# A change to a kernel

A Trainium2 kernel in raw Bass. Each change is traced through the code before it is run; then its result is given, and at the end why.

## The inputs

From the reference program:

~~~python
kernel_name = 'mk_gnn_preln_d4_gnn_r32_743ca8'
~~~

The reference program's inputs, by name, type and shape:

~~~text
x: float32 [625, 512]
src: int32 [20000]
dst: int32 [20000]
edge_type_10: int32 [20000]
edge_weight: float32 [20000]
node_vec1: float32 [625, 1]
L0_gnn_W1: float32 [512, 512]
L0_gnn_b1: float32 [512]
L0_gnn_W2: float32 [512, 512]
L0_gnn_b2: float32 [512]
L1_gnn_W1: float32 [512, 64]
L1_gnn_b1: float32 [64]
L1_gnn_W2: float32 [64, 512]
L1_gnn_b2: float32 [512]
L2_gnn_f_w1: float32 [64, 16]
L2_gnn_f_b1: float32 [16]
L2_gnn_f_w2: float32 [16, 16]
L2_gnn_f_b2: float32 [16]
L2_gnn_s1_w: float32 [4, 16, 512]
L2_gnn_s1_b: float32 [4, 512]
L2_gnn_b1_w: float32 [4, 16, 512]
L2_gnn_b1_b: float32 [4, 512]
L2_gnn_wq: float32 [4, 512, 512]
L2_gnn_bq: float32 [4, 512]
L2_gnn_wk: float32 [4, 512, 512]
L2_gnn_bk: float32 [4, 512]
L2_gnn_wv: float32 [4, 512, 512]
L2_gnn_bv: float32 [4, 512]
L2_gnn_wo: float32 [4, 512, 512]
L2_gnn_bo: float32 [4, 512]
L2_gnn_s2_w: float32 [4, 16, 512]
L2_gnn_s2_b: float32 [4, 512]
L2_gnn_b2_w: float32 [4, 16, 512]
L2_gnn_b2_b: float32 [4, 512]
L2_gnn_m_w1: float32 [4, 512, 512]
L2_gnn_m_b1: float32 [4, 512]
L2_gnn_m_w2: float32 [4, 512, 512]
L2_gnn_m_b2: float32 [4, 512]
L3_gnn_Wq: float32 [2, 512, 512]
L3_gnn_bq: float32 [2, 512]
L3_gnn_Wk: float32 [2, 512, 512]
L3_gnn_bk: float32 [2, 512]
L3_gnn_Wv: float32 [2, 512, 512]
L3_gnn_bv: float32 [2, 512]
L3_gnn_Ws: float32 [2, 512, 512]
L3_gnn_bs: float32 [2, 512]
L3_gnn_W1: float32 [512, 1024]
L3_gnn_b1: float32 [1024]
L3_gnn_W2: float32 [1024, 512]
L3_gnn_b2: float32 [512]
L3_gnn_ln_g: float32 [512]
L3_gnn_ln_b: float32 [512]
~~~

## The kernel

This version passes the check below. Parts that the changes do not touch are left out, as marked.

~~~python
from contextlib import ExitStack
import concourse.bass as bass
import numpy as np
from concourse import mybir
FP32, F32R = mybir.dt.float32, mybir.dt.float32r
BF16, FP16, I32, I16 = mybir.dt.bfloat16, mybir.dt.float16, mybir.dt.int32, mybir.dt.int16
ALU = mybir.AluOpType
ACT = mybir.ActivationFunctionType
N, D, E = 625, 512, 20000
TILES, R = 5, 125
C = D // 128
H2 = 314
# ... lines 13 to 24 left out
ET = E // R
CHUNKS = 5
CT = ET // CHUNKS
PACK = float(1 << 12)
# ... lines 29 to 37 left out
        self.before = list(counts)
# ... lines 39 to 103 left out
lo:t3_1 lo:t3_2 lo:t3_4 lo:t3_3 lo:pv2 lo:pv3 res:o0 st:o0 scl:n2_0 shift:n2_0 res:o1 st:o1 scl:n2_1 res:o2
st:o2 lo:a2_0 shift:n2_1 res:o3 scl:n2_2 shift:n2_2 st:o3 lo:a2_1 scl:n2_3 shift:n2_3 lo:a2_2 res:o4 st:o4
scl:n2_4 shift:n2_4 lo:a2_3 lo:a2_4 lo:f1 lo:f0 lo:f2 lo:f3 res:p0 st:p0 res:p1 st:p1 scl:n1_0 res:p2
shift:n1_0 st:p2 res:p3 lo:a1_0 scl:n1_1 shift:n1_1 st:p3 res:p4 scl:n1_2 shift:n1_2 lo:a1_1 vb:v0 st:p4
# ... lines 108 to 119 left out
spo0 scale:s0_0 ws2 scale:s0_1 spo1 scale:s0_2 spo2 scale:s0_3 scale:s0_4 row1:0 scale:s1_0 row1:1 scale:s1_1
row1:2 row1:3 scale:s1_2 scale:s1_3 row1:4 scale:s1_4 scale:s2_0 scale:s2_1 scale:s2_2 scale:s2_3 spp0
scale:s2_4 spf0 spp1 scale:s3_0 scale:s3_1 scale:s3_2 scale:s3_3 scale:s3_4 spo3 rstd:n2_0 spf1 spp2 rstd:n2_1
rstd:n2_2 spf2 spf3 rstd:n2_3 spp3 row2:0 rstd:n2_4 spv0 row2:1 row2:2 spv1 ws3 spv2 row2:3 rstd:n1_0
rstd:n1_1 spq0 spv3 row2:4 rstd:n1_2 spq1 spq2 rstd:n1_3 rstd:n1_4 spk0 spk1 spq3 spk2 spk3
# ... lines 125 to 157 left out
spw0 spw1 scale:s0_0 scale:s0_1 spw2 scale:s0_2 spw3 scale:s0_3 scale:s0_4 scale:s1_0 scale:s1_1 scale:s1_2
scale:s1_3 scale:s1_4 scale:s2_0 scale:s2_1 scale:s2_2 scale:s2_3 scale:s2_4 scale:s3_0 scale:s3_1 scale:s3_2
scale:s3_3 scale:s3_4 scale:s4_0 scale:s4_1 scale:s4_2 scale:s4_3 scale:s4_4 spq0 spq1 scale:s5_0 scale:s5_1
scale:s5_2 scale:s5_3 spk0 spk1 scale:s5_4 scale:s6_0 spv0 spv1 scale:s6_1 scale:s6_2 scale:s6_3 scale:s6_4
scale:s7_0 scale:s7_1 scale:s7_2 scale:s7_3 scale:s7_4 spv2 spv3 spq2 spq3 spk2 spk3
# ... lines 163 to 169 left out
def build(nc, a, out):
    sizes = dict(res=10240, mask=12576, w0=16384, w1=16384, w2=16384, yt=20480, qk=20096, v=20480,
# ... lines 172 to 193 left out
    res = sb("res", "res", [R, TILES, D])
# ... lines 195 to 203 left out
    rstd = small("rstd", [R, TILES])
    nmr = small("nmr", [R, TILES])
# ... lines 206 to 277 left out
    def split_weights(pool, steps, slot, split_sem, pieces=range(C), cols=D):
        for kk in pieces:
# ... lines 280 to 283 left out
            pool.tensor_tensor(w[slot][1][:, kk, 0:cols], w_raw[slot][:, kk, 0:cols],
                               w[slot][0][:, kk, 0:cols].bitcast(FP32), ALU.subtract).then_inc(split_sem, 1)
    def dve_stats(dve, steps, t, source, stats_done):
        steps.done(dve.bn_stats(stats[:, t, :], source))
        steps.wait(dve)
        own(dve)
        dve.bn_aggr(mv[:, t, :], stats[:, t, :]).then_inc(stats_done, 1)
    def pool_rstd(pool, steps, t, rstd_done):
        own(pool)
        steps.done(pool.tensor_scalar(rstd[:, t:t + 1], mv[:, t, 1:2], EPS, 1.0, ALU.add, ALU.mult))
        steps.wait(pool)
        steps.done(pool.tensor_tensor(rstd[:, t:t + 1], rstd[:, t:t + 1], neg_half[:, :], ALU.pow))
        steps.wait(pool)
        own(pool)
        pool.tensor_scalar(nmr[:, t:t + 1], mv[:, t, 0:1], rstd[:, t:t + 1], -1.0, ALU.mult,
                           ALU.mult).then_inc(rstd_done, 1)
    def act_hi(act, jobs, name, it, out_ap, in_ap, hi_done, bias=0.0):
        jobs.wait_filled(act, name, it)
        act.activation(out_ap, in_ap, ACT.Identity, bias=bias).then_inc(hi_done, 1)
# ... lines 303 to 316 left out
    def dve_scores(dve, jobs, u, it, scale):
# ... lines 318 to 321 left out
        dve.tensor_tensor_reduce(out=halves(prob[:, u % RING_P, :]), in0=wide(s, 0, R),
                                 in1=halves(mask[:, u % TILES, :]), scale=-scale, scalar=1e20, op0=ALU.add,
                                 op1=ALU.min, accum_out=low[:, o:o + 1]).then_inc(jobs.drained[s], 1)
    def act_exp(act, jobs, u, it, exp_done):
        jobs.wait_drained(act, f"s{u // TILES}_{u % TILES}", it)
        o = u % SMALL_RING
        act.activation(prob[:, u % RING_P, :], prob[:, u % RING_P, :], ACT.Exp, bias=low[:, o:o + 1], scale=-1.0,
# ... lines 329 to 347 left out
                           ALU.mult).then_inc(scaled, 1)
    def pt_view(part, t):
        return pt[part][:, :, t_slice(t)]
    cnt = sb("cnt", "p", [R, TILES, W])
    cnt_i = cnt[:].bitcast(I32)
    ids = [sb(n, "rows", [R, ET], I32, skip) for n, skip in (("dst_i", 0), ("src_i", 640))]
    dstf = sb("dstf", "rows", [R, ET], FP32, 1280)
    srcf = sb("srcf", "rows", [R, ET], FP32, 1920)
    srcm = sb("srcm", "rows", [R, ET], FP32, 2560)
    srcv = sb("srcv", "rows", [R, ET], FP32, 3200)
    upper = sb("upper", "rows", [R, ET], FP32, 3840)
    node = sb("node", "qk", [R, W], FP16)
    OH = 8
    oh_d = sb("oh_d", "qk", [R, OH, W], BF16, 1280)
    oh_s = sb("oh_s", "qk", [R, OH, H2], BF16, 1280 + OH * W * 2)
    OHA = (1, 3, 5, 7)
    nsrcm = sb("nsrcm", "rows", [R, ET], FP32, 4480)
    nsrcv = sb("nsrcv", "rows", [R, ET], FP32, 5120)
    away = sb("away", "qk", [R, len(OHA), H2], BF16, 1280 + OH * W * 2 + OH * H2 * 2)
    offset = sb("offset", "pt", [R, 1])
    above = sb("above", "ot", [R, TILES, H2], I16)
    below = sb("below", "ot", [R, TILES, H2], I16, 3200)
    sums = sb("sums", "ot", [R, TILES, W], I16, 6400)
    diagonal_ones = sb("diagonal_ones", "ot", [R, R], I16, 12800)
    above_last = sb("above_last", "ot", [R, TILES, H2], I32, 13056)
    h_pair = pair("h", "yt", [R, TILES, D])
    bi = pair("bi", "pt", [R, TILES, W])
    b2row = sb("b2row", "cond", [R, D])
    w_l1 = [t[:].rearrange("p c n -> p (c n)") for t in (w_raw[2], w[2][0], w[2][1])]
    one_row = sb("one_row", "v", [1, D], FP32, TILES * D * 4 + 3 * W * 4)
    CONST = TILES * D * 4 + 3 * W * 4 + D * 4
    f_w1 = sb("f_w1", "v", [64, COND], FP32, CONST)
    f_w2 = sb("f_w2", "v", [COND + 1, 128], FP32, CONST + 64)
    f_b1 = sb("f_b1", "v", [COND, 1], FP32, CONST + 576)
    freq = sb("freq", "v", [64, 1], FP32, CONST + 592)
    quarter = sb("quarter", "v", [64, 1], FP32, CONST + 608)
    shift = sb("shift", "v", [64, 1], FP32, CONST + 624)
    noise = sb("noise", "res", [64, W])
    angle = sb("angle", "res", [64, W])
    phase = sb("phase", "res", [64, W], FP32, W * 4)
    turns = sb("turns", "res", [64, W], I32, 2 * W * 4)
    emb = sb("emb", "res", [64, W], FP32, 2 * W * 4)
    pre = sb("pre", "res", [COND, W])
    sig = sb("sig", "res", [COND, W], FP32, W * 4)
    act1 = sb("act1", "res", [32, W], FP32, 3 * W * 4)
    def bank(n, cols=H2):
        return ps[n // 2][0:R, 512 * (n % 2):512 * (n % 2) + cols]
    s_ids, s_x0, s_node, s_idf = sem("ids_loaded"), sem("x_loaded"), sem("node_made"), sem("ids_ready")
    s_wl = [sem(f"w{n}_loaded") for n in range(3)]
    s_small = sem("columns_loaded")
    s_oh, s_oha, s_away, s_ohu = sem("onehots_ready"), sem("onehots_of_act_ready"), sem("distances"), sem("onehots_used")
    s_cf = sem("counts_filled")
    s_last, s_fa, s_fd = sem("last_counts_added"), sem("counts_above_as_floats"), sem("counts_below_ready")
    s_above, s_below = sem("counts_above"), sem("counts_below")
    s_added, s_ident = sem("counts_added"), sem("identity_made")
    s_st0, s_rs0, s_hn0, s_hh, s_hl = sem("a_stats"), sem("a_rstd"), sem("a_norm"), sem("a_hhi"), sem("a_hlo")
    s_k, s_fw, s_row1, s_wl1 = sem("constants_and_pads"), sem("c_weights_ready"), sem("b2row_loaded"), sem("l1_w_loaded")
    s_noise, s_wszero, s_wsz = sem("c_noise_loaded"), sem("ws_zeroed"), sem("ws_constant_rows")
# ... lines 406 to 411 stand in the diff
        sp.dma_start(x[:], a["x"].rearrange("(t p) f -> p t f", p=R)).then_inc(s_x0, 16)
        sp.wait_ge(s_x0, 16)
        for n, name in enumerate(("L0_gnn_W1", "L0_gnn_W2")):
            sp.dma_start(w_raw[n][:], a[name].rearrange("(c p) n -> p c n", p=128)).then_inc(s_wl[n], 16)
        with nc.allow_non_contiguous_dma("bias columns"):
            for dst, name, pat in ((b0c, "L0_gnn_b1", 1), (bq2, "L2_gnn_bq", 2), (bk2, "L2_gnn_bk", 2),
                                   (bm2, "L2_gnn_m_b1", 2), (bq3, "L3_gnn_bq", 2), (bk3, "L3_gnn_bk", 2),
                                   (bs3, "L3_gnn_bs", 2), (b1c3, "L3_gnn_b1", 1)):
                src = a[name] if pat == 1 else a[name].rearrange("b n -> (b n)")
                sp.dma_start(dst[:], src.rearrange("(c p) -> p c", p=128)).then_inc(s_small, 16)
            sp.dma_start(b1c[:], a["L1_gnn_b1"].rearrange("(n a) -> n a", a=1)).then_inc(s_small, 16)
            sp.dma_start(f_b1[:], a["L2_gnn_f_b1"].rearrange("(n a) -> n a", a=1)).then_inc(s_fw, 16)
        sp.dma_start(b2row[:], row(a["L0_gnn_b2"])).then_inc(s_row1, 16)
        sp.dma_start(f_w1[:], a["L2_gnn_f_w1"]).then_inc(s_fw, 16)
        sp.dma_start(w_l1[0][:, 0:4 * HID].rearrange("p (c n) -> p c n", c=C),
                     a["L1_gnn_W1"].rearrange("(c p) n -> p c n", p=128)).then_inc(s_wl1, 16)
        sp.dma_start(w_l1[0][0:HID, 4 * HID:4 * HID + D], a["L1_gnn_W2"]).then_inc(s_wl1, 16)
        sp.dma_start(w_l1[0][HID:HID + 1, 4 * HID:4 * HID + D],
                     a["L1_gnn_b2"].rearrange("(a n) -> a n", a=1)).then_inc(s_wl1, 16)
        sp.wait_ge(s_k, 2)
        for quad in range(4):
            cols = slice(32 * quad, 32 * quad + COND)
            sp.dma_start(f_w2[0:COND, cols], a["L2_gnn_f_w2"]).then_inc(s_fw, 16)
            sp.dma_start(f_w2[COND:COND + 1, cols], a["L2_gnn_f_b2"].rearrange("(a n) -> a n", a=1)).then_inc(s_fw, 16)
            sp.dma_start(f_w2[COND:COND + 1, 32 * quad + COND:32 * quad + COND + 2],
                         one_row[:, 0:2]).then_inc(s_fw, 16)
        sp.wait_ge(s_wszero, 1)
        for quad in range(4):
            sp.dma_start(ws_raw[32 * quad + COND + 1:32 * quad + COND + 2, 0, :], one_row[:]).then_inc(s_wsz, 16)
    def count_pool(pool):
        steps = Steps(s_pa)
        pool.iota(node[:], [[1, W]], base=0, channel_multiplier=0,
                  allow_small_or_imprecise_dtypes=True).then_inc(s_node, 1)
        steps.done(pool.memset(ident[:], 0.0))
        steps.wait(pool)
        steps.done(pool.affine_select(out=ident[:], in_=ident[:], compare_op=ALU.not_equal, fill=1.0, base=0,
                                      pattern=[[-1, 128]], channel_multiplier=1))
        steps.done(pool.memset(neg_half[:], -0.5))
        steps.done(pool.memset(offset[:], -0.49))
        steps.done(pool.memset(neg_one[:], -1.0))
        steps.done(pool.memset(one[:], 1.0))
# ... lines 453 to 461 stand in the diff
        for quad in range(2):
            part = slice(32 * quad, 32 * quad + 32)
            steps.done(pool.iota(freq[part, :], [[0, 1]], base=1, channel_multiplier=1,
                                 allow_small_or_imprecise_dtypes=True))
            steps.done(pool.memset(quarter[part, :], 0.25 * quad))
            steps.done(pool.memset(shift[part, :], float(np.pi / 2) * quad))
            steps.wait(pool)
        pool.tensor_scalar(freq[:], freq[:], float(np.float32(2 * np.pi / 16)), 1.0, ALU.mult,
                           ALU.mult).then_inc(s_k, 1)
# ... lines 471 to 480 stand in the diff
            pool.tensor_tensor(cnt_i[:, m, H2:W], cnt_i[:, m, H2:W], above_last[:, m, :], ALU.add).then_inc(s_last, 1)
        pool.wait_ge(s_hl, TILES)
        pool.memset(act1[:], 1.0).then_inc(s_k, 1)
        pool.memset(noise[:, N:W], 0.0).then_inc(s_k, 1)
    def count_dve(dve):
        steps = Steps(s_va)
        dve.wait_ge(s_ids, 32)
        dve.tensor_copy(dstf[:], ids[0][:]).then_inc(s_idf, 1)
        steps.done(dve.tensor_copy(srcf[:], ids[1][:]))
        steps.wait(dve)
        steps.done(dve.tensor_scalar(upper[:], srcf[:], float(H2), None, ALU.is_ge))
        steps.wait(dve)
        dve.tensor_scalar(srcv[:], upper[:], PACK - 1, 1.0, ALU.mult, ALU.add).then_inc(s_idf, 1)
        dve.scalar_tensor_tensor(out=srcm[:], in0=upper[:], scalar=-float(H2), in1=srcf[:], op0=ALU.mult,
                                 op1=ALU.add).then_inc(s_idf, 1)
        dve.wait_ge(s_idf, 3)
        dve.tensor_scalar(nsrcm[:], srcm[:], -1.0, None, ALU.mult).then_inc(s_idf, 1)
        dve.tensor_scalar(nsrcv[:], srcv[:], -1.0, None, ALU.mult).then_inc(s_idf, 1)
        dve.wait_ge(s_node, 1)
        def onehots(tile, o, first):
            if not first:
                dve.wait_ge(s_ohu, tile - OH + 1)
            dve.tensor_scalar(oh_d[:, o, :], node[:], dstf[:, bass.ds(tile, 1)], None,
                              ALU.is_equal).then_inc(s_oh, 1)
            if o not in OHA:
                dve.tensor_scalar(oh_s[:, o, :], node[:, 0:H2], srcm[:, bass.ds(tile, 1)],
                                  srcv[:, bass.ds(tile, 1)], ALU.is_equal, ALU.mult).then_inc(s_oh, 1)
        def unpack(c, m):
            n = c * TILES + m
            dve.wait_ge(s_above, n + 1)
            high, lower = (sums[:, m, H2:W], sums[:, m, 0:H2]) if c == 0 else (above[:, m, :], below[:, m, :])
            if c == CHUNKS - 1:
                high = above_last[:, m, :]
            dve.scalar_tensor_tensor(out=lower, in0=high, scalar=-PACK, in1=bank(n % 8), op0=ALU.mult,
                                     op1=ALU.add).then_inc(s_below, 1)
        def add(c):
            dve.wait_ge(s_below, (c + 1) * TILES)
            if c == 0:
                dve.wait_ge(s_ident, 1)
                steps.done(dve.tensor_copy(diagonal_ones[:], ident[0:R, 0:R]))
                steps.wait(dve)
                for m in range(TILES):
                    here = sums[:, m, t_slice(m)]
                    ins = dve.tensor_tensor(here, here, diagonal_ones[:], ALU.add)
            else:
                dve.wait_ge(s_added, c)
                steps.done(dve.tensor_tensor(sums[:, :, 0:H2], sums[:, :, 0:H2], below[:], ALU.add))
# ... lines 528 to 533 stand in the diff
                if c > 0 and o == TILES - 1:
                    for m in range(TILES):
# ... lines 536 to 554 stand in the diff
                unpack(CHUNKS - 1, m)
            if m > 0:
                dve.wait_ge(s_below, (CHUNKS - 1) * TILES + m)
                dve.tensor_tensor(cnt[:, m - 1, 0:H2], sums[:, m - 1, 0:H2], below[:, m - 1, :],
                                  ALU.add).then_inc(s_fd, 1)
    def count_act(act):
        act.wait_ge(s_idf, 5)
        act.wait_ge(s_node, 1)
        def move(c):
            for m in range(TILES):
                n = c * TILES + m
                act.wait_ge(s_cf, n + 1 if c == CHUNKS - 1 else (c + 1) * TILES)
                if c > 1:
                    act.wait_ge(s_added, c)
                high = above[:, m, :] if c else sums[:, m, H2:W]
                if c == CHUNKS - 1:
                    high = above_last[:, m, :]
                act.activation(high, bank(n % 8), ACT.Identity, bias=offset[:, 0:1],
                               scale=1 / PACK).then_inc(s_above, 1)
        def onehots(c, j, first=False, which=range(len(OHA))):
            for n in which:
                o = OHA[n]
                tile, nth = j * OH + (c * CT + o), j * len(OHA) + (c * (CT // OH) * len(OHA) + n)
                if not first:
                    act.wait_ge(s_oha, nth - len(OHA) + 1)
                act.activation(away[:, n, :], node[:, 0:H2], ACT.Abs,
                               bias=nsrcm[:, bass.ds(tile, 1)]).then_inc(s_away, 1)
                act.wait_ge(s_away, nth + 1)
                if not first:
                    act.wait_ge(s_ohu, tile - OH + 1)
                act.activation(oh_s[:, o, :], away[:, n, :], ACT.Relu, bias=srcv[:, bass.ds(tile, 1)],
                               scale=nsrcv[:, bass.ds(tile, 1)]).then_inc(s_oha, 1)
        for c in range(CHUNKS):
            onehots(c, 0, c == 0, range(2))
            if c > 0:
# ... lines 590 to 607 stand in the diff
            act.activation(cnt[:, m, H2:W], cnt_i[:, m, H2:W], ACT.Copy).then_inc(s_fa, 1)
    def count_pe(pe):
        before = [sum(1 if p in OHA else 2 for p in range(o + 1)) for o in range(OH)]
        by_act = [sum(p in OHA for p in range(o + 1)) for o in range(OH)]
        GROUPS = CT // OH
        def ready(c, j, o):
            pe.wait_ge(s_oh, j * before[-1] + (c * GROUPS * before[-1] + before[o]))
            if by_act[o]:
                pe.wait_ge(s_oha, j * by_act[-1] + (c * GROUPS * by_act[-1] + by_act[o]))
        def count(c, o, m, start=False, stop=False):
            return pe.matmul(bank((c * TILES + m) % 8), oh_d[:, o, t_slice(m)], oh_s[:, o, :], start=start, stop=stop)
        def edge_tile(c, j, o, stop=False):
            ready(c, j, o)
            for m in range(TILES):
                ins = count(c, o, m, stop=stop)
            ins.then_inc(s_ohu, 1)
        for c in range(CHUNKS):
            FREE = range(3) if c else range(TILES)
            for o in range(2):
                ready(c, 0, o)
                for m in FREE:
                    ins = count(c, o, m, start=o == 0)
            if c > 0:
                pe.wait_ge(s_below, (c + 1) * TILES - 8)
                for o in range(2):
                    for m in range(3, TILES):
                        ins = count(c, o, m, start=o == 0)
            ins.then_inc(s_ohu, 2)
            for o in range(2, OH):
                edge_tile(c, 0, o)
            with pe.Fori(1, GROUPS - 1) as j:
                for o in range(OH):
                    edge_tile(c, j, o)
            if c < CHUNKS - 1:
                for o in range(OH):
                    edge_tile(c, GROUPS - 1, o, o == OH - 1)
                pe.wait_ge(s_ohu, (c + 1) * CT)
                pe.sem_inc(s_cf, TILES)
            else:
                for m in range(TILES):
                    for o in range(OH):
                        if m == 0:
                            ready(c, GROUPS - 1, o)
                        ins = count(c, o, m, stop=o == OH - 1)
                    ins.then_inc(s_cf, 1)
    ai_hi = sb("ai_hi", "ot", [R, TILES, W], F32R)
    ai_lo = sb("ai_lo", "ot", [R, 3, W], F32R, TILES * W * 4)
    ai_lo2 = sb("ai_lo2", "v", [R, 2, W], F32R, TILES * D * 4)
    def ai(part, t):
        return ai_hi[:, t, :] if part == 0 else ai_lo[:, t, :] if t < 3 else ai_lo2[:, t - 3, :]
    agg = pair("agg", "qk", [128, C, W])
    ft = pair("ft", "yt", [128, C, W])
    scratch = [sb("scratch0", "v", [R, W], FP32, TILES * D * 4 + 2 * W * 4), sb("scratch1", "rows", [R, W])]
    ht1 = pair("ht1", "qk", [128, C, W])
    ONES = HID + 1
    EARLY, LATE = TILES - 1, N - 256
    r_t = sb("r_t", "pt", [HID, W], FP32, TILES * W * 4)
    r_nat = [sb(f"r_nat_{p}", "pt", [R, TILES, ONES], F32R, (TILES + 1 + n) * W * 4) for n, p in enumerate(("hi", "lo"))]
# ... lines 666 to 672 left out
    entry_names = [r_jobs.get(n, n) for n in begun([n for n in ENTRY_PE if n not in ("ga.1", "ga.2")])]
# ... lines 674 to 698 left out
    def split_ws(pool, steps):
# ... lines 700 to 702 left out
        steps.done(pool.tensor_tensor(ws[64:128], ws_raw[64:128], ws[64:128].bitcast(FP32), ALU.subtract))
# ... lines 704 to 707 left out
    def entry_sp(sp):
        load_ws(sp, 1, 0)
        sp.wait_ge(s_hl, TILES)
# ... lines 711 to 725 left out
    def entry_pool(pool, first):
        steps = Steps(s_p1)
        def split(part_in, high, lower, done):
# ... lines 729 to 731 left out
            pool.tensor_tensor(lower, part_in, high.bitcast(FP32), ALU.subtract).then_inc(done, 1)
        for op in ENTRY_POOL:
# ... lines 734 to 740 left out
            elif kind[:2] == "xb":
                if t == 0:
                    pool.wait_ge(s_row1, 16)
                    pool.wait_ge(s_hn0, TILES)
                pool.tensor_tensor(x[:, t, :], x[:, t, :], b2row[:], ALU.add).then_inc(s_xb1, 1)
            elif kind[:2] == "dg":
                entry.wait_drained(pool, f"b{t}")
                diagonal = mask[:, t, t_slice(t)]
                pool.tensor_tensor(diagonal, diagonal, ident[0:R, 0:R], ALU.subtract).then_inc(s_dg, 1)
# ... lines 750 to 768 left out
            elif kind == "rd":
                pool.wait_ge(s_st1, (TILES if name[0] == "p" else 0) + t + 1)
                pool_rstd(pool, steps, t, s_rs1)
            elif kind == "rd2":
                pool.wait_ge(s_sq, t + 1)
                own(pool)
                mean, variance = mv[:, t, 0:1], rstd[:, t:t + 1]
# ... lines 776 to 779 left out
                steps.done(pool.tensor_tensor(nmr[:, t:t + 1], mean, mean, ALU.mult))
                steps.wait(pool)
                steps.done(pool.tensor_tensor(variance, variance, nmr[:, t:t + 1], ALU.subtract))
# ... lines 783 to 788 left out
    def entry_act(act):
        steps = Steps(s_as)
        def hi(out_ap, in_ap):
            act.activation(out_ap, in_ap, ACT.Copy).then_inc(s_h1, 1)
        def five(ap, t):
            return ap[:, t, 0:N].rearrange("p (a b) -> p a b", a=TILES)
        for op in ENTRY_ACT:
# ... lines 796 to 800 left out
            elif kind == "mk":
                s = entry.at[name][0]
                act.wait_ge(s_l1, e_lo1.index(name) + 1)
                act.activation(five(mask, t), blocks(s, TILES, R), ACT.Copy).then_inc(entry.drained[s], 1)
# ... lines 805 to 810 left out
            elif kind == "pre":
                s = entry.wait_filled(act, "c1")
                act.activation(halves(pre[:]), wide(s, 0, COND), ACT.Identity,
                               bias=f_b1[:, 0:1]).then_inc(entry.drained[s], 1)
            elif kind == "exp":
                entry.wait_drained(act, "c1")
                act.activation(sig[:], pre[:], ACT.Exp, scale=-1.0).then_inc(s_cond, 1)
            elif kind[:2] == "mx":
# ... lines 819 to 822 left out
                steps.done(act.activation(logs, counts, ACT.Relu, bias=neg_one[:, 0:1]))
                steps.done(act.activation(counts, counts, ACT.Relu, bias=far[:, 0:1], scale=NOEDGE))
                steps.wait(act)
                act.activation(logs, logs, ACT.Ln, bias=one[:, 0:1]).then_inc(s_mx, 1)
            elif kind == "hi" and name[0] == "f":
# ... lines 828 to 830 left out
                steps.done(act.activation(wide(s), wide(s), ACT.Relu, bias=b0c[:, t:t + 1]))
                steps.wait(act)
                hi(halves(ft[0][:, t, :]), wide(s))
            elif kind == "hc":
                s = entry.wait_filled(act, "c2")
                act.wait_ge(s_xb1, TILES)
                act.activation(halves(cond[:]), wide(s), ACT.Copy).then_inc(s_cond, 1)
            elif kind == "nm":
                act.wait_ge(s_rs1, (TILES if name[0] == "p" else 0) + t + 1)
                sums = dict(accum_out=total[:, t:t + 1]) if name[0] == "p" else {}
                act.activation(res[:, t, :], x[:, t, :], ACT.Relu, bias=nmr[:, t:t + 1], scale=rstd[:, t:t + 1],
                               **sums).then_inc(s_hn1, 1)
            elif kind == "sq":
                act.wait_ge(s_hn1, TILES + t + 1)
                act.activation(y1[:], res[:, t, :], ACT.Square, accum_out=squares[:, t:t + 1]).then_inc(s_sq, 1)
# ... lines 846 to 848 left out
            elif kind == "rl":
                s = entry.at["r"][0]
                if name == "A":
                    act.wait_ge(s_rt, 1)
                    act.activation(r_t[:, 0:EARLY * R], ps[s][0:HID, 0:EARLY * R], ACT.Relu, bias=b1c[:, 0:1]).then_inc(s_rt, 1)
                else:
                    entry.wait_filled(act, "r")
                    act.activation(r_t[:, EARLY * R:N], ps[s][0:HID, 512 + EARLY * R - LATE:512 + N - LATE], ACT.Relu,
                                   bias=b1c[:, 0:1]).then_inc(entry.drained[s], 1)
# ... lines 858 to 874 left out
            elif kind[:2] == "tm":
                s = entry.wait_filled(act, f"m{t}")
                act.activation(five(mask3, t), blocks(s, TILES, R), ACT.Copy,
                               scale=SCALE3 / SCALE2).then_inc(entry.drained[s], 1)
# ... lines 879 to 885 left out
    def entry_dve(dve, first):
        steps = Steps(s_v1)
        def five(ap, t):
            return ap[:, t, 0:N].rearrange("p (a b) -> p a b", a=TILES)
        def lo(name, out_ap, in_ap, hi_ap, done):
            dve.wait_ge(s_h1, e_hi.index(name) + 1)
            dve.tensor_tensor(out_ap, in_ap, hi_ap.bitcast(FP32), ALU.subtract).then_inc(done, 1)
        for op in ENTRY_DVE:
# ... lines 894 to 924 left out
            elif kind[:2] == "mf":
                dve.wait_ge(s_mx, t + 1)
                dve.scalar_tensor_tensor(out=mask[:, t, :], in0=scratch[t % 2][:], scalar=SCALE2, in1=mask[:, t, :],
                                         op0=ALU.mult, op1=ALU.subtract).then_inc(s_m, 1)
            elif kind == "lo" and name[0] == "f":
                lo(name, halves(ft[1][:, t, :]), wide(s), halves(ft[0][:, t, :]), entry.drained[s])
            elif kind == "lc":
                s = entry.at["c2"][0]
                dve.wait_ge(s_cond, 5)
                steps.done(dve.tensor_tensor(halves(cond[32:64, :]), wide(s, 32, 64),
                                             halves(cond[32:64, :].bitcast(FP32)), ALU.subtract))
                steps.wait(dve)
                dve.tensor_tensor(halves(cond[96:128, :]), wide(s, 96, 128), halves(cond[96:128, :].bitcast(FP32)),
                                  ALU.subtract).then_inc(entry.drained[s], 1)
# ... lines 939 to 943 left out
            elif kind == "st":
                entry.wait_drained(dve, name)
                dve_stats(dve, steps, t, x[:, t, :], s_st1)
# ... lines 947 to 970 left out
    def entry_pe(pe, modulation, norm_transposes, v_tile):
# ... lines 972 to 998 left out
        for op in ENTRY_PE:
            name, _, piece = op.partition(".")
            kind, parts = name[0], (int(piece),) if piece else (0, 1)
# ... lines 1002 to 1016 left out
            elif kind == "g" and name != "ga":
                if t == 0 and 0 in parts:
                    pe.wait_ge(s_hl, TILES)
                for half in parts:
                    pe_wide(pe, entry, name, 0, lambda i, kk: h_pair[i][:, kk, t * 128:(t + 1) * 128],
# ... lines 1022 to 1053 left out
            elif kind == "y":
                pe.wait_ge(s_hn1, t + 1)
                pe_transposes(pe, entry, name, 0, lambda b: res[:, t, b * 128:(b + 1) * 128], C, R, 128)
# ... lines 1057 to 1164 left out
    def body(eng, run):
        with eng.Fori(0, BLOCKS - 1) as it:
# ... lines 1167 to 1207 left out
    def pool_rstd_only(pool, steps, count, t):
        pool.wait_ge(s_st, count + (t + 1))
        own(pool)
        steps.done(pool.tensor_scalar(rstd[:, t:t + 1], mv[:, t, 1:2], EPS, 1.0, ALU.add, ALU.mult))
        steps.wait(pool)
        own(pool)
        pool.tensor_tensor(rstd[:, t:t + 1], rstd[:, t:t + 1], neg_half[:, :], ALU.pow).then_inc(s_rs, 1)
    def middle_pool(pool):
# ... lines 1216 to 1218 left out
        def weights(steps, n, it, loads, pieces=range(C)):
# ... lines 1220 to 1222 left out
        def run(it, jobs, at, more):
            steps = loop if more else last
            steps.body(it if more else 0)
            def add_row(n, t, done):
                pool.wait_ge(s_rows[n], it * 16 + 16)
                pool.tensor_tensor(res[:, t, :], res[:, t, :], rows[n][:], ALU.add).then_inc(done, 1)
            for op in LOOP_POOL:
# ... lines 1230 to 1232 left out
                if kind == "scale":
# ... lines 1234 to 1239 left out
                elif kind == "rstd":
# ... lines 1241 to 1253 left out
            else:
                pool.wait_ge(s_x, 16)
                for t in range(TILES):
                    pool.wait_ge(s_xb2, it * TILES + t + 1)
                    pool.tensor_tensor(res[:, t, :], res[:, t, :], xe[:, t, :], ALU.add).then_inc(s_xin, 1)
# ... lines 1259 to 1261 left out
                for t in range(TILES):
                    pool.wait_ge(s_st, norm_count(1, BLOCKS) + t + 1)
                    pool_rstd(pool, steps, t, s_rs)
# ... lines 1265 to 1270 left out
    def add_residual(dve, jobs, at, name, t):
        s = jobs.wait_filled(dve, name, at)
        dve.tensor_tensor(res[:, t, :], ps[s][0:R, 0:D], res[:, t, :], ALU.add).then_inc(jobs.drained[s], 1)
    def scale_part(dve, jobs, at, name, t, count, s_y):
# ... lines 1275 to 1278 left out
        s_y.done(dve.scalar_tensor_tensor(out=y0[:, t % 2, :], in0=res[:, t, :], scalar=mv[:, t, 0:1], in1=ps[s][0:R, 0:D],
                                          op0=ALU.subtract, op1=ALU.mult))
    def shift_part(dve, jobs, at, name, t, count, s_y):
# ... lines 1282 to 1286 left out
        dve.scalar_tensor_tensor(out=y2[:, t % 2, :], in0=y0[:, t % 2, :], scalar=rstd[:, t:t + 1], in1=ps[s][0:R, D:2 * D],
                                 op0=ALU.mult, op1=ALU.add).then_inc(jobs.drained[s], 1)
    def norm_lo(dve, jobs, at, name, t, count):
        dve.wait_ge(s_hi, count)
        s = jobs.at[name][0]
        dve.tensor_tensor(yt[1][:, :, t_slice(t)], blocks(s, C), yt[0][:, :, t_slice(t)].bitcast(FP32),
                          ALU.subtract).then_inc(jobs.drained[s], 1)
    def e_lo(dve, t):
        dve.wait_ge(s_eh, t + 1)
        s = last_jobs.at[f"e{t}"][0]
        dve.tensor_tensor(yt[1][:, :, t_slice(t)], blocks(s, C), yt[0][:, :, t_slice(t)].bitcast(FP32),
                          ALU.subtract).then_inc(last_jobs.drained[s], 1)
# ... lines 1299 to 1304 left out
    def v_lo3(dve, layer, t):
        dve.wait_ge(s_vh3, layer * TILES + t + 1)
        dve.tensor_tensor(vs_lo(t), by_head(xn[:, t % 2, :]), vs_hi(t).bitcast(FP32),
                          ALU.subtract).then_inc(s_vd3, 1)
# ... lines 1309 to 1314 left out
    def v_lo(dve, block, t):
        dve.wait_ge(s_vh, block * TILES + t + 1)
        dve.tensor_tensor(v[1][:, t, :], vtmp[:, t % 2, :], v[0][:, t, :].bitcast(FP32),
                          ALU.subtract).then_inc(s_vd, 1)
    def middle_dve(dve):
# ... lines 1320 to 1324 left out
        def run(it, jobs, at, more):
# ... lines 1326 to 1330 left out
            for op in LOOP_DVE:
# ... lines 1332 to 1335 left out
                if kind == "sc":
# ... lines 1337 to 1340 left out
                    dve.tensor_tensor_reduce(out=halves(prob[:, u % RING_P, :]), in0=wide(s, 0, R),
                                             in1=halves(mask[:, u % TILES, :]), scale=-1 / SCALE2, scalar=1e20,
# ... lines 1343 to 1346 left out
                elif kind == "lo" and name[0] == "t":
                    s = wait_hi(name)
                    dve.tensor_tensor(pt_view(1, t), blocks(s, TILES, R), pt_view(0, t).bitcast(FP32),
                                      ALU.subtract).then_inc(jobs.drained[s], 1)
                elif kind == "lo" and name[0] in "qk":
                    s = wait_hi(name)
                    buf, bias = (q, bq2) if name[0] == "q" else (k, bk2)
                    dve.scalar_tensor_tensor(out=halves(buf[t % 2][1][:]), in0=wide(s),
                                             scalar=bias[:, bass.ds(it * C + t, 1)],
                                             in1=halves(buf[t % 2][0][:]).bitcast(FP32), op0=ALU.add,
                                             op1=ALU.subtract).then_inc(jobs.drained[s], 1)
                elif kind == "lo" and name[0] == "p":
                    s = wait_hi(name)
                    dve.tensor_tensor(halves(ot[1][:, t, :]), wide(s), halves(ot[0][:, t, :]).bitcast(FP32),
                                      ALU.subtract).then_inc(jobs.drained[s], 1)
                elif kind == "lo" and name[0] == "a":
                    norm_lo(dve, jobs, at, name, t, hi_count(name, it))
                elif kind == "lo":
                    s = jobs.at[name][0]
                    dve.wait_ge(s_fh, it * C + f_order.index(name) + 1)
                    dve.tensor_tensor(halves(ht[1][:, t, :]), wide(s), halves(ht[0][:, t, :]).bitcast(FP32),
                                      ALU.subtract).then_inc(jobs.drained[s], 1)
# ... lines 1369 to 1372 left out
                elif kind == "res":
# ... lines 1374 to 1378 left out
                elif kind == "st":
                    jobs.wait_drained(dve, name, at)
                    dve_stats(dve, steps, t, res[:, t, :], s_st)
# ... lines 1382 to 1389 left out
            if not more:
                for name in ended(last_steps[last_steps.index("p0.0"):]):
                    t = int(name[1])
                    if name[0] == "p":
# ... lines 1394 to 1396 left out
                        dve_stats(dve, steps, t, res[:, t, :], s_st)
                    elif name[0] == "e":
                        e_lo(dve, t)
                        dve.wait_ge(s_hn, t + 1)
                        dve.tensor_tensor(res[:, t, :], res[:, t, :], xe[:, t, :], ALU.add).then_inc(s_sum, 1)
# ... lines 1402 to 1409 left out
    def v_hi3(act, jobs, layer, t):
        jobs.wait_drained(act, f"v{t}")
        act.activation(vs_hi(t), by_head(xn[:, t % 2, :]), ACT.Copy).then_inc(s_vh3, 1)
    def v_hi(act, jobs, at, block, t):
# ... lines 1414 to 1416 left out
        act.activation(v[0][:, t, :], vtmp[:, t % 2, :], ACT.Copy).then_inc(s_vh, 1)
    def middle_act(act):
        entry_act(act)
        def run(it, jobs, at, more):
            for op in LOOP_ACT:
# ... lines 1422 to 1425 left out
                if kind == "exp":
# ... lines 1427 to 1429 left out
                    act.activation(prob[:, u % RING_P, :], prob[:, u % RING_P, :], ACT.Exp, bias=low[:, o:o + 1],
                                   scale=-1.0, accum_out=denom[:, o:o + 1]).then_inc(s_ex, 1)
                elif kind == "relu":
                    jobs.wait_filled(act, name, at)
                    act.activation(wide(s), wide(s), ACT.Relu, bias=bm2[:, bass.ds(it * C + t, 1)]).then_inc(s_fr, 1)
                elif kind == "vh":
                    v_hi(act, jobs, at, it + 1, t)
                elif name[0] == "f":
                    act.wait_ge(s_fr, it * C + f_order.index(name) + 1)
                    act.activation(halves(ht[0][:, t, :]), wide(s), ACT.Copy).then_inc(s_fh, 1)
                elif name[0] in "qk":
                    buf, bias = (q, bq2) if name[0] == "q" else (k, bk2)
                    act_hi(act, jobs, name, at, halves(buf[t % 2][0][:]), wide(s), s_hi, bias[:, bass.ds(it * C + t, 1)])
# ... lines 1443 to 1449 left out
        for name in ("N0", "N1", "e0", "N2", "e1", "N3", "e2", "N4", "e3", "v0", "e4", "v1", "v2", "v3", "v4"):
            t = int(name[1])
            if name[0] == "N":
                act.wait_ge(s_rs, norm_count(1, BLOCKS) + t + 1)
                act.activation(xe[:, t, :], res[:, t, :], ACT.Relu, bias=nmr[:, t:t + 1],
                               scale=rstd[:, t:t + 1]).then_inc(s_hn, 1)
            elif name[0] == "e":
                s = last_jobs.wait_filled(act, name)
                act.activation(enc[:, :, t_slice(t)], blocks(s, C), ACT.Copy).then_inc(s_enc, 1)
                act.activation(yt[0][:, :, t_slice(t)], blocks(s, C), ACT.Copy).then_inc(s_eh, 1)
            else:
                v_hi3(act, last_jobs, 0, t)
    def middle_pe(pe):
# ... lines 1463 to 1506 left out
        def run(it, jobs, at, more):
            for name in loop_steps if more else last_steps:
                name, _, piece = name.partition(".")
                kind, parts = name[0], (int(piece),) if piece else (0, 1)
# ... lines 1511 to 1604 left out
    left = LAYER_POOL[LAYER_POOL.index(f"scale:s{HEADS3 - 1}_{TILES - 1}") + 1:]
    left.sort(key=lambda op: "qkv".index(op[2]))
    def layers_pool(pool):
        steps = Steps(s_pt)
        for it in range(LAYERS):
            for op in LAYER_POOL:
                if it + 1 == LAYERS and op in left:
                    continue
                if op[:5] == "scale":
# ... lines 1614 to 1623 left out
    def layers_dve(dve):
        steps = Steps(s_vt)
        for it, jobs in enumerate(layer_jobs):
            def wait_hi(name):
                dve.wait_ge(s_hi3, it * len(hi_order3) + hi_order3.index(name) + 1)
            for op in LAYER_DVE:
# ... lines 1630 to 1637 left out
                elif kind == "lo" and name[0] == "t":
                    wait_hi(name)
                    t, s = int(name[3]), jobs.at[name][0]
                    dve.tensor_tensor(pt_view(1, t), blocks(s, TILES, R), pt_view(0, t).bitcast(FP32),
                                      ALU.subtract).then_inc(jobs.drained[s], 1)
                elif kind == "lo":
# ... lines 1644 to 1647 left out
                    if name[0] == "q":
                        high, lower, l0, bias = qd[c % 2][odd], ql[c % 2][odd], p0, bq3
                    else:
                        high, lower, l0, bias = kd[c % 2][odd], kd[c % 2][odd], 64 - p0, bk3
                    dve.scalar_tensor_tensor(out=halves(lower[l0:l0 + 64, :]), in0=wide(s, p0, p1),
                                             scalar=bias[p0:p1, b:b + 1], in1=halves(high[p0:p1, :]).bitcast(FP32),
                                             op0=ALU.add, op1=ALU.subtract).then_inc(jobs.drained[s] if odd else s_even, 1)
# ... lines 1655 to 1673 left out
                elif kind == "xl":
                    c = int(name)
                    dve.wait_ge(s_xh, it * C + c + 1)
                    dve.tensor_tensor(yt[1][:, c, :], acc[:, c, :], yt[0][:, c, :].bitcast(FP32),
                                      ALU.subtract).then_inc(s_xt, 1)
# ... lines 1679 to 1682 left out
    def layers_act(act):
        for it, jobs in enumerate(layer_jobs):
            for op in LAYER_ACT:
# ... lines 1686 to 1692 left out
                elif kind == "hi":
                    c, odd = int(name[1]), int(name[2] == "o")
                    p0, p1 = 64 * odd, 64 * odd + 64
                    buf, bias = (qd, bq3) if name[0] == "q" else (kd, bk3)
                    act_hi(act, jobs, name[:2], 0, halves(buf[c % 2][odd][p0:p1, :]), wide(jobs.at[name[:2]][0], p0, p1),
                           s_hi3, bias[p0:p1, it * C + c:it * C + c + 1])
                elif kind == "du":
# ... lines 1700 to 1702 left out
                    act.activation(high[64 - 64 * odd:128 - 64 * odd, :], high[64 * odd:64 * odd + 64, :].bitcast(FP32),
                                   ACT.Copy).then_inc(s_du, 1)
                elif it + 1 == LAYERS:
                    continue
                elif kind == "xh":
# ... lines 1708 to 1712 left out
                    act.activation(yt[0][:, c, :], acc[:, c, :], ACT.Copy).then_inc(s_xh, 1)
                else:
                    v_hi3(act, jobs, it + 1, int(name[1]))
    def layers_pe(pe):
        for it, jobs in enumerate(layer_jobs):
# ... lines 1718 to 1732 left out
            for name in LAYER_PE:
                name, _, piece = name.partition(".")
                kind, parts = name[0], (int(piece),) if piece else (0, 1)
# ... lines 1736 to 1797 left out
    def final_sp(sp):
        for t in range(TILES):
            sp.wait_ge(z_o, t + 1)
            sp.dma_start(out[t * R:(t + 1) * R, :], res[:, t, :]).then_inc(z_out, 16)
        sp.wait_ge(z_out, 16 * TILES)
    def final_pool(pool):
        steps = Steps(z_pd)
        def rstd_of(t, count):
            pool.wait_ge(z_st, count + 1)
            steps.done(pool.tensor_scalar(rstd[:, t:t + 1], mv[:, t, 1:2], EPS, 1.0, ALU.add, ALU.mult))
            steps.wait(pool)
            own(pool)
            pool.tensor_tensor(rstd[:, t:t + 1], rstd[:, t:t + 1], neg_half[:, :], ALU.pow).then_inc(z_rs, 1)
# ... lines 1811 to 1813 left out
        for t in range(TILES):
            rstd_of(t, t)
# ... lines 1816 to 1821 left out
        for t in range(TILES):
            final_jobs.wait_filled(pool, f"a{t}")
            pool.tensor_tensor(nrm[:, t, :], nrm[:, t, :], rows[0][:], ALU.add).then_inc(z_nb, 1)
            pool.tensor_tensor(res[:, t, :], res[:, t, :], rows[2][:], ALU.add).then_inc(z_xs, 1)
        for t in range(TILES):
            rstd_of(t, TILES + t)
    def final_dve(dve):
        steps = Steps(z_vd)
        def scaled(t, source):
            dve.scalar_tensor_tensor(out=yg[:, t % 2, :], in0=source, scalar=mv[:, t, 0:1], in1=rows[1][:],
                                     op0=ALU.subtract, op1=ALU.mult).then_inc(z_y, 1)
        def lo_t(t):
            dve.wait_ge(z_hi, t + 1)
            s = final_jobs.at[f"a{t}"][0]
            dve.tensor_tensor(yt[1][:, :, t_slice(t)], blocks(s, C), yt[0][:, :, t_slice(t)].bitcast(FP32),
                              ALU.subtract).then_inc(final_jobs.drained[s], 1)
        def first_norm(t):
            s = final_jobs.at[f"n{t}"][0]
            dve.wait_ge(z_st, t + 1)
            dve.scalar_tensor_tensor(out=yg[:, t % 2, :], in0=ps[s][0:R, 0:D], scalar=mv[:, t, 0:1], in1=rows[1][:],
                                     op0=ALU.subtract, op1=ALU.mult).then_inc(final_jobs.drained[s], 1)
        def first_shift(t):
            final_jobs.wait_drained(dve, f"n{t}")
            dve.wait_ge(z_rs, t + 1)
            dve.scalar_tensor_tensor(out=nrm[:, t, :], in0=yg[:, t % 2, :], scalar=rstd[:, t:t + 1], in1=rows[2][:],
# ... lines 1847 to 1849 left out
        for t in range(TILES):
            s = final_jobs.wait_filled(dve, f"n{t}")
            own(dve)
            dve_stats(dve, steps, t, ps[s][0:R, 0:D], z_st)
# ... lines 1854 to 1861 left out
        for c in range(F):
            s = final_jobs.at[f"f{c}"][0]
            dve.wait_ge(z_fh, c + 1)
            dve.tensor_tensor(halves(ut[1][:, c, :]), wide(s), halves(ut[0][:, c, :]).bitcast(FP32),
                              ALU.subtract).then_inc(final_jobs.drained[s], 1)
        for t in range(TILES):
# ... lines 1868 to 1871 left out
            dve_stats(dve, steps, t, nrm[:, t, :], z_st)
# ... lines 1873 to 1875 left out
            dve.scalar_tensor_tensor(out=yg[:, t % 2, :], in0=nrm[:, t, :], scalar=mv[:, t, 0:1], in1=rows[1][:],
                                     op0=ALU.subtract, op1=ALU.mult).then_inc(z_y, 1)
# ... lines 1878 to 1880 left out
            dve.scalar_tensor_tensor(out=res[:, t, :], in0=yg[:, t % 2, :], scalar=rstd[:, t:t + 1], in1=res[:, t, :],
                                     op0=ALU.mult, op1=ALU.add).then_inc(z_o, 1)
    def final_act(act):
        def hi_t(t):
            act_hi(act, final_jobs, f"a{t}", 0, yt[0][:, :, t_slice(t)], blocks(final_jobs.at[f"a{t}"][0], C), z_hi)
        def relu(c):
            s = final_jobs.wait_filled(act, f"f{c}")
            act.activation(wide(s), wide(s), ACT.Relu, bias=b1c3[:, c:c + 1]).then_inc(z_fr, 1)
            act.wait_ge(z_fr, c + 1)
            act.activation(halves(ut[0][:, c, :]), wide(s), ACT.Copy).then_inc(z_fh, 1)
# ... lines 1891 to 1894 left out
    def final_pe(pe):
        for name in final_steps:
            name, _, piece = name.partition(".")
            kind, parts = name[0], (int(piece),) if piece else (0, 1)
# ... lines 1899 to 1981 left out
~~~

## The check

Each version is built for the chip and then run in the instruction-level simulator with its race detector on. The run must end, and the outputs must be finite and agree with the reference within bounds. A version can fail by a data race, a semaphore race, a deadlock, NaN or inf, wrong values, a read of memory that it has not written, or a refusal by the build. The simulator fills memory that was never written with NaN and refuses most reads of bytes that still belong to an earlier tile.

## Change 1, to the kernel above

~~~diff
--- before.py
+++ after.py
@@ -406,6 +406,8 @@
     s_wsl, s_wss = sem("ws_loaded"), sem("ws_split")
     s_pa, s_va = sem("a_pool_steps"), sem("a_dve_steps")
     s_ws0 = [sem(f"l0_w{n}_split") for n in range(3)]
+    NORM_AT = {1: (0, 1), 2: (2, 3), 3: (4,)}
+    LOW_AT = {2: (0,), 3: (1, 2), CHUNKS: (3, 4)}
     def count_sp(sp):
         sp.dma_start(ids[0][:], a["dst"].rearrange("(p t) -> p t", t=ET)).then_inc(s_ids, 16)
         sp.dma_start(ids[1][:], a["src"].rearrange("(p t) -> p t", t=ET)).then_inc(s_ids, 16)
@@ -453,9 +455,6 @@
         steps.done(pool.memset(far[:], -NOEDGE))
         steps.wait(pool)
         pool.sem_inc(s_ident, 1)
-        for t in range(TILES):
-            pool.wait_ge(s_st0, t + 1)
-            pool_rstd(pool, steps, t, s_rs0)
         pool.memset(one_row[:], 1.0).then_inc(s_k, 1)
         pool.memset(f_w2[:], 0.0).then_inc(s_k, 1)
         pool.memset(ws_raw[:], 0.0).then_inc(s_wszero, 1)
@@ -471,10 +470,26 @@
         pool.memset(mask[:, :, N:W], 0.0).then_inc(s_k, 1)
         for part in bi:
             pool.memset(part[:, :, N:W].bitcast(FP32), 0.0).then_inc(s_k, 1)
-        for n in range(2 * C):
+        def piece(n):
             pool.wait_ge(s_ohu, 40 + 14 * n)
             pool.wait_ge(s_wl[n // C], 16)
             split_weights(pool, steps, n // C, s_ws0[n // C], [n % C])
+        def rstd_of(t):
+            pool.wait_ge(s_st0, t + 1)
+            pool_rstd(pool, steps, t, s_rs0)
+        piece(0)
+        for t in NORM_AT[1]:
+            rstd_of(t)
+        piece(1)
+        piece(2)
+        for t in NORM_AT[2]:
+            rstd_of(t)
+        piece(3)
+        piece(4)
+        for t in NORM_AT[3]:
+            rstd_of(t)
+        for n in range(5, 2 * C):
+            piece(n)
         pool.wait_ge(s_added, CHUNKS - 1)
         for m in range(TILES):
             pool.wait_ge(s_above, (CHUNKS - 1) * TILES + m + 1)
@@ -528,6 +543,10 @@
                 total = cnt_i[:, :, H2:W] if c == CHUNKS - 2 else sums[:, :, H2:W]
                 ins = dve.tensor_tensor(total, sums[:, :, H2:W], above[:], ALU.add)
             ins.then_inc(s_added, 1)
+        def low_part(t):
+            dve.wait_ge(s_hh, t + 1)
+            dve.tensor_tensor(h_pair[1][:, t, :], res[:, t, :], h_pair[0][:, t, :].bitcast(FP32),
+                              ALU.subtract).then_inc(s_hl, 1)
         for c in range(CHUNKS):
             for o in range(OH):
                 onehots(c * CT + o, o, c == 0)
@@ -536,19 +555,21 @@
                         unpack(c - 1, m)
             for o in range(OH):
                 onehots(c * CT + OH + o, o, False)
-                if c == 0 and o >= OH - TILES:
-                    if o == OH - TILES:
+                norms = NORM_AT.get(c, ())
+                if o >= OH - len(norms):
+                    t = norms[o - OH + len(norms)]
+                    if t == 0:
                         dve.wait_ge(s_x0, 16)
-                    dve_stats(dve, steps, o + TILES - OH, x[:, o + TILES - OH, :], s_st0)
+                    dve_stats(dve, steps, t, x[:, t, :], s_st0)
             if c > 0:
                 add(c - 1)
+            for t in LOW_AT.get(c, ()):
+                low_part(t)
             with dve.Fori(2, CT // OH) as j:
                 for o in range(OH):
                     onehots(j * OH + (c * CT + o), o, False)
-        for t in range(TILES):
-            dve.wait_ge(s_hh, t + 1)
-            dve.tensor_tensor(h_pair[1][:, t, :], res[:, t, :], h_pair[0][:, t, :].bitcast(FP32),
-                              ALU.subtract).then_inc(s_hl, 1)
+        for t in LOW_AT[CHUNKS]:
+            low_part(t)
         dve.wait_ge(s_added, CHUNKS - 1)
         for m in range(TILES + 1):
             if m < TILES:
@@ -590,18 +611,14 @@
                 move(c - 1)
             onehots(c, 0, c == 0, range(2, len(OHA)))
             onehots(c, 1)
-            if c == 0:
-                onehots(c, 2)
-                for t in range(TILES):
-                    act.wait_ge(s_rs0, t + 1)
-                    act.activation(res[:, t, :], x[:, t, :], ACT.Relu, bias=nmr[:, t:t + 1],
-                                   scale=rstd[:, t:t + 1]).then_inc(s_hn0, 1)
-                    act.wait_ge(s_hn0, t + 1)
-                    act.activation(h_pair[0][:, t, :], res[:, t, :], ACT.Copy).then_inc(s_hh, 1)
-                onehots(c, 3)
-            else:
-                with act.Fori(2, CT // OH) as j:
-                    onehots(c, j)
+            onehots(c, 2)
+            for t in NORM_AT.get(c, ()):
+                act.wait_ge(s_rs0, t + 1)
+                act.activation(res[:, t, :], x[:, t, :], ACT.Relu, bias=nmr[:, t:t + 1],
+                               scale=rstd[:, t:t + 1]).then_inc(s_hn0, 1)
+                act.wait_ge(s_hn0, t + 1)
+                act.activation(h_pair[0][:, t, :], res[:, t, :], ACT.Copy).then_inc(s_hh, 1)
+            onehots(c, 3)
         move(CHUNKS - 1)
         for m in range(TILES):
             act.wait_ge(s_last, m + 1)
~~~

### Trace

1. The hunks in order.
 - Hunk 1 adds two Python tables, `NORM_AT = {1: (0, 1), 2: (2, 3), 3: (4,)}` and `LOW_AT = {2: (0,), 3: (1, 2), 5: (3, 4)}`.
 - Hunk 2 removes the five Pool rstd steps that stood before the memsets of `one_row`, `f_w2` and `ws_raw`; it touches `s_st0`, `s_rs0`, `s_k`, `s_wszero`.
 - Hunk 3 puts those steps between the weight splits: piece 0, rstd 0-1, pieces 1-2, rstd 2-3, pieces 3-4, rstd 4, pieces 5-7.
 - Hunk 4 wraps the DVE low part of h in `low_part`.
 - Hunk 5 moves `dve_stats` to chunks 1-3 and the low parts to chunks 2, 3 and the end.
 - Hunk 6 unrolls ACT groups 2 and 3 for every chunk and places the norms between them, touching `res`, `h_pair[0]`, `s_hn0`, `s_hh`.

2. Constants: ET = 20000/125 = 160, CT = 32, OH = 8, and 4 groups per chunk. ACT makes four one-hots per group, so 16 per chunk. The old `act.Fori(2, CT // OH)` ran j = 2, 3, and the new code runs 2, 3 explicitly. For c = 1, j = 2, n = 0: `tile = 16 + 33 = 49` and `nth = 8 + 16 = 24`, with waits `s_oha >= 21`, `s_away >= 25` and `s_ohu >= 42`. These are what the register form gives. The last trip, c = 4, j = 3, n = 3, has tile 159 and nth 79. `bass.ds` already took Python integers for groups 0 and 1. The counts of `s_away` and `s_oha` are unchanged.

3. Stats indices. In chunk 0, `norms` is empty, so the test is `o >= 8` and never holds. In chunk 1, o = 6 gives `norms[0] = 0` and o = 7 gives 1. In chunk 2 they are 2 and 3. In chunk 3, o = 7 gives 4, and chunk 4 has none. Each t occurs once and in ascending order, so `s_st0` still counts t + 1. The load wait `dve.wait_ge(s_x0, 16)` goes with t == 0, the first of them, and later t follow it on the same engine.

4. Does ACT read `x` before the load? It has no `s_x0` wait of its own. It waits `s_rs0 >= t + 1`, which Pool raises after `s_st0 >= t + 1`, which DVE raises after the x load. This chain is intact.

5. Steps counters. Pool's `steps` in the moved `pool_rstd` is the same object on `s_pa`. Its operand `neg_half` is followed by a `steps.wait(pool)` ahead of `sem_inc(s_ident)`, long before piece 0. The add, pow and nmr instructions each have a wait between them inside `pool_rstd`. On DVE, `add(c)` for c > 0 does a `steps.done` with no wait of its own, and the chunk 3 stats then raise `s_va` again. All those increments come from the one DVE queue and the next `steps.wait` follows them. The class body is left out; the printed uses show done-then-wait as its contract, and stats and adds already shared it.

6. Does Pool block ACT in chunk 1? ACT waits `s_rs0 >= 1` after `onehots(1, 2)`, whose last tile 55 needed `s_ohu >= 48`. Pool reaches rstd 0 after `s_ohu >= 40`, already met. Stats 0 are issued by DVE after tile 46, whose wait is `s_ohu >= 39`, and stats 1 after tile 47, with `s_ohu >= 40`. ACT had issued its one-hots for those tiles already, so nothing there waits on the norm. The split also needs `s_wl[0]`, an SP load issued after only the x wait. No cycle here.

7. Chunk 2: ACT's last wait before its norm is for tile 87, `s_ohu >= 80`. Pool needs 68 for piece 2, then `s_st0 >= 3` and 4, given after DVE tiles 78 and 79. Chunk 3: ACT has passed `s_ohu >= 112`, Pool needs 96 for piece 4, and stats 4 follow tile 111. Pool is thus never waiting for a count that PE can reach only after ACT leaves its norm. Pieces 5-7 wait for 110, 124 and 138, and nothing inside the count loop waits for them.

8. Can `low_part` stop DVE while ACT needs DVE? In chunk 2 it waits `s_hh >= 1`, made in ACT's chunk 1. DVE had passed tile 79, which waits `s_ohu >= 72`, so ACT had made chunk 2 one-hots and had already left its chunk 1 norm. In chunk 3 it waits `s_hh >= 2` and 3; the third is made in ACT's chunk 2, where the prerequisites are stats 2 and Pool's 68. DVE passed `s_ohu >= 104`, so ACT was in chunk 3 already. The final pair needs 4 and 5, made in chunks 2 and 3. It closes.

9. The move and add chain. ACT's `move(2)` in chunk 3 waits `s_added >= 2`, from `add(1)`, which DVE issues in chunk 2 ahead of `low_part(0)`. `move(3)` in chunk 4 waits for 3, from `add(2)` in chunk 3 ahead of `low_part(1)`. PE's `s_below` wait comes from `unpack` in group 0, before any stats. No new edge points backwards.

10. Does Pool lose an ordering by memsetting early? `one_row` starts in `v` at TILES*D*4 + 3*W*4, and `f_w2` at CONST + 64. Of the tensors written meanwhile in `v`, `f_w1` and `f_b1` lie at CONST and CONST + 576 by their printed offsets. SP still waits `s_k >= 2`, the first two increments, and `s_wszero >= 1` before its DMAs into `f_w2` and `ws_raw`. The declaration of `ws_raw` is left out. In the old order its memset did not wait for ACT's reads of x or for one-hot work, so overlap with those would have been unordered before too. An overlap with something read only before the old stats cannot be fully excluded from print. The `bi` pads lie at columns N:W, away from `offset` at `pt` byte 0.

11. Does anything use `res` or `yt` during chunks 1-3? The aliases in `res` (noise, act1, angle and others) are first written after `s_hl >= TILES`: `pool.wait_ge(s_hl, TILES)` precedes the memsets of `act1` and `noise`, and `entry_sp` also waits for it. `h_pair` fills `yt` with 2 x 10240 bytes, and the counting tensors lie in `rows`, `qk`, `pt`, `ot` and `p`. PE reads h after `pe.wait_ge(s_hl, TILES)`. The update of x in the entry waits `s_hn0 >= TILES`. `s_hl` still receives exactly five increments, all from DVE.

12. Same-engine hazards. The Trainium skill's VectorE page says that the pipeline drain does not make a read after write safe without a semaphore. `low_part` reads `res` and `h_pair[0]`, both ACT's, behind `s_hh`; the ACT copy itself waits `s_hn0`, so both writes are complete when `s_hh` rises. The neighbours of the moved instructions (one-hots, `add`, weight pieces) touch other tensors.

13. Legality: no new operand shape arises, no Pool instruction touches PSUM, and no allocation is added. The functions `piece` and `rstd_of` are local and defined before use.

14. Weighing: no fault was found. The riskiest new access is DVE's read of `res[:, t, :]` in the middle of the chunks, closed by `dve.wait_ge(s_hh, t + 1)`; the riskiest wait is ACT's on `s_rs0`, closed by Pool's thresholds 40, 68 and 96 against ACT's 48, 80 and 112. What remains is the unseen placement of `ws_raw`. The forecast is a pass.

Verdict before the run: it passes the check (chance of passing: 90 in 100).

### Result

The version failed with a data race.

~~~text
RaceCondition: Single-core race (core 0)
READ(offset_128) without proper synchronization with prior op WRITE(offset_128) which is Pool instruction #10, but this READ is only synchronized with Pool instructions through #6.
Prior Instruction I-466 :  PL Memset out=[dt.float32@offset_128_set:[[1, 125], [1, 1]]] mode=Const constant=3204112712  update:S[a_pool_steps]++1
Current Instruction I-5607 : ACT Activation wait:S[counts_filled]>=5 out=[dt.int16@sums_131_set+314:[[3140, 125], [1, 314]]] in=[dt.float32@ps0_set:[[1024, 125], [1, 314]], dt.float32@offset_128_set:[[1, 125], [1, 1]], 0.000244140625, 0] func=ActivationFunctionType.Identity  update:S[counts_above]++1
~~~

## Trying a fix

The current instruction is ACT's first `act.activation(high, bank(n % 8), ..., bias=offset[:, 0:1], scale=1 / PACK)`: `s_cf >= 5`, `sums` from column 314 and `ps0` identify `move(0)` with m = 0. The prior one is Pool's `pool.memset(offset[:], -0.49)`; 3204112712 is the bit pattern of -0.49. Pool instruction #10 writes the bias, but ACT is ordered only through #6. Before the change, ACT waited for `s_rs0` in chunk 0, and Pool raised it after `steps.wait(pool)` had covered the constants. With `NORM_AT` starting at chunk 1, the first such wait follows `onehots(1, 2)`, later than `move(0)`. Removing the norm block from `c == 0` set the fault off. ACT needs a wait covering the finished memset. `s_ident` supplies it, and before the first move it leaves chunk 0's one-hots free.

~~~diff
--- before.py
+++ after.py
@@ -583,4 +583,6 @@
         act.wait_ge(s_node, 1)
         def move(c):
+            if c == 0:
+                act.wait_ge(s_ident, 1)
             for m in range(TILES):
                 n = c * TILES + m
~~~

Pool raises `s_ident` after `steps.wait(pool)`, so the wait covers the memset of `offset` for every move. Pool waits on no other engine before that increment, so no cycle arises, and `s_ident` keeps its single increment. ACT's other constants, `neg_one`, `far` and `one`, are read after this wait too. The remaining risk is another ordering once carried by the early norms, such as the placement of `ws_raw`, which may show only now. Chance of passing: 88 in 100.

The patched version passed the check.

The run confirms the cause: one wait on `s_ident` ahead of `move(0)` orders the bias read, and no second fault showed. It does not settle a chip, where the patched version was not run. The patch cures the fault. It gives up no part of the change, and chunk 0's one-hots on ACT still start without waiting for Pool's constants. The printed code shows no other place to mend, and the worry over `ws_raw` was not borne out.

## Why change 1 failed

The case turns on a rule that the Trainium skill's overview gives: engines run in parallel, and unsynchronized access to the same memory is a real hazard. Before the change, chunk 0's `act.wait_ge(s_rs0, t + 1)` protected the read, though it stood there for the norms.

A chip has no order here either. The memset is early on Pool and the read comes after all of chunk 0's counts, so a wrong bias is possible but probably rare (not run).

The trace in hindsight. No step visited ACT's read of `offset`. Step 9 followed `move(2)` and `move(3)` and skipped `move(0)`, the one move that now precedes every `s_rs0` wait. Step 5 tested `neg_half` among the Pool constants, which Pool reads itself, and step 10 named `offset` only for its bytes. Step 4 treated `s_rs0` as guarding `x` alone, and step 14 called it only a deadlock risk. The unchecked assumption was that moving a wait takes away nothing but its own pair. Listing ACT's waits up to `move(0)` would have shown it: `s_idf`, `s_node`, `s_oha`, `s_away`, `s_ohu` and `s_cf`, none behind the memset.

The tile and threshold counts in steps 2, 3, 6, 7 and 8 recount correctly. Step 10 is wrong that the old memset of `ws_raw` did not wait for one-hot work: it stood behind `pool.wait_ge(s_st0, 5)`, and DVE issued those stats after tile 15, which waits for `s_ohu >= 8`. The move therefore took away an order behind PE's use of tiles 0 to 7 as well. Step 10's worry over `ws_raw` was reported neither for the failing version nor for the patched version, which passed.

To carry over. When a cross-engine wait is moved later, list the reads and writes between its old and new place that relied on it, constants such as a bias tile included and also those on engines that wait for the waiting engine. Each that conflicts with an access which the wait covered needs another order behind that access.
